# Transformer decoder layer with retention, cross-attention and a gated feed-forward block

A Trainium2 kernel in Tile, and a series of changes to it. Each change is traced through the code, then its result is given.

The kernel runs a decay-masked self-attention, a cross-attention over 722 context rows plus the 100 own tokens, and a gated feed-forward block, with a normalization after each. The operands of the large products are split into a high and a low float32r part, and `mm3` sums three TensorE products in a PSUM bank; from unit 1 on, `seven` forms the gate and up projections from seven block products. Most weights pass through staging tag `wst` (three buffers) into tag `w` (four buffers), and PSUM has three `a`, four `s` and one `v` bank. In the feed-forward part `hidden` fills `hd` tiles, `down` adds one or two units at a time into `y2`, and the last units are added in two column ranges interleaved with the final normalization. Tile derives waits from tile accesses and frees a slot after its tile's last access.

## The inputs

The reference program's inputs, by name, type and shape:

~~~text
x: float32 [8, 100, 1024]
ctx_2048: float32 [8, 722, 1024]
L0_attn_Wq: float32 [1024, 1024]
L0_attn_Wk: float32 [1024, 1024]
L0_attn_Wv: float32 [1024, 2048]
L0_attn_Wg: float32 [1024, 2048]
L0_attn_Wo: float32 [2048, 1024]
L0_attn_g_norm_weight: float32 [256]
L0_xattn_wq: float32 [1024, 2048]
L0_xattn_wk: float32 [1024, 512]
L0_xattn_wv: float32 [1024, 512]
L0_xattn_wo: float32 [2048, 1024]
L0_xattn_wk_ctx: float32 [1024, 512]
L0_xattn_wv_ctx: float32 [1024, 512]
L0_xattn_q_norm_w: float32 [128]
L0_xattn_k_norm_w: float32 [128]
L0_ffn_w_gate: float32 [4096, 1024]
L0_ffn_w_up: float32 [4096, 1024]
L0_ffn_w_down: float32 [1024, 4096]
~~~

## The kernel

This version passes the check below.

~~~python
import math
import concourse.bass as bass
import concourse.tile as tile
from concourse import bass_isa, mybir
from concourse.masks import make_identity
from concourse._compat import with_exitstack
F32 = mybir.dt.float32
FR = mybir.dt.float32r
AF = mybir.ActivationFunctionType
ALU = mybir.AluOpType
PSUM = bass.MemoryType.PSUM
DRAM = bass.MemoryType.DRAM
RED = bass_isa.ReduceOp
P = 128
B, T, D = 8, 100, 1024
NB = 4
N = NB * T
KT = D // P
QT = KT // 2
SC, SH = 722, 362
SN = [SH, SC - SH]
NC = 7
ORDER = (6, 5, 0, 1, 2, 3, 4)
C5 = SC - 5 * P
R6 = SC + T - 6 * P
T6 = T - R6
N6 = 4 * R6
NH1 = 8
NKV = 4
NHID = 32
GRP = 4
UNITS = NHID // 2
NE = 7
LAST = 3
CUT = 5 * T
NEG = -1.0e30
LN_EXP = "natural_log_exp_and_others"
@with_exitstack
def decoder_layer(ctx, tc, xT, cT, w1, wo1, w2, wo2, wc, w3, wd, gw, qw, kw, trig, dec, mask, out):
    nc = tc.nc
    def sbuf(name, bufs, side=None):
        return tc.tile_pool(name=name, bufs=bufs, side=side, reuse_waits="tile")
    cp = ctx.enter_context(sbuf("const", 1))
    wp = ctx.enter_context(sbuf("wp", 1))
    dr = ctx.enter_context(tc.tile_pool(name="dr", bufs=1, space=DRAM))
    ps = ctx.enter_context(tc.tile_pool(name="ps", bufs=1, space=PSUM))
    banks = {"a": 3, "s": 4, "v": 1}
    def bank(tag):
        return ps.tile([P, 512], F32, tag=tag, name=tag, bufs=banks[tag])
    def f32(ap):
        return ap.bitcast(F32)
    def bt(ap):
        return ap.rearrange("p (b t) -> p b t", b=NB)
    def split(dst, src):
        split2(dst[:, 0], dst[:, 1], src)
    def split2(hi, lo, src):
        nc.scalar.copy(hi, src)
        nc.vector.tensor_tensor(lo, src, f32(hi), ALU.subtract)
    def load_w(src, w=None):
        st = wp.tile([P, KT * P], F32, tag="wst", name="wst", bufs=3)
        nc.sync.dma_start(out=st, in_=src)
        if w is None:
            w = wp.tile([P, 2, KT * P], FR, tag="w", name="w", bufs=4)
        split(w, st)
        return w
    def load_ws(i):
        w = wp.tile([P, 2, KT * P], FR, tag="w", name="w", bufs=4)
        nc.sync.dma_start(out=f32(w), in_=f32(wcd[i]))
        return w
    def mm3(acc, lh, ll, rh, rl, start, stop):
        nc.tensor.matmul(acc, lh, rh, start=start, stop=False)
        nc.tensor.matmul(acc, lh, rl, start=False, stop=False)
        nc.tensor.matmul(acc, ll, rh, start=False, stop=stop)
    def mmw(acc, w, k, rh, rl, start, stop):
        c = slice(k * P, (k + 1) * P)
        mm3(acc, w[:, 0, c], w[:, 1, c], rh, rl, start, stop)
    turn = [0]
    def acc_tag():
        turn[0] += 1
        return "aaasss"[turn[0] % 6]
    def proj(w, z, n=N, tag="a"):
        acc = bank(tag)[:, :n]
        for k in range(KT):
            t = z[k // QT]
            mmw(acc, w, k, t[:, 0, k % QT, :n], t[:, 1, k % QT, :n], k == 0, k == KT - 1)
        return acc
    def ln_exp():
        tc.keep_in_program_order(nc.scalar.preload_act_table_set(LN_EXP))
    def inv_root(pool, ss, eps, n=N):
        r = pool.tile([P, n], F32, tag="r0", name="r0")
        nc.scalar.activation(r, ss, AF.Ln, bias=eps)
        nc.scalar.activation(r, r, AF.Exp, scale=-0.5)
        q = pool.tile([P, n], F32, tag="r1", name="r1")
        nc.scalar.activation(q, r, AF.Square)
        nc.vector.scalar_tensor_tensor(q, ss, eps, q, ALU.add, ALU.mult)
        nc.vector.scalar_tensor_tensor(q, q, 3.0, r, ALU.subtract, ALU.mult)
        return q
    def all_red(pool, x, tag, op=RED.add):
        y = pool.tile([P, N], F32, tag=tag, name=tag)
        nc.gpsimd.partition_all_reduce(y, x, P, op)
        return y
    def rope(pool, acc, cosw, sinw, tag="t1"):
        t1 = pool.tile([P, N], F32, tag=tag, name=tag)
        t2 = pool.tile([P, N], F32, tag="t2", name="t2")
        a = bt(acc)
        h = P // 2
        nc.vector.tensor_tensor(bt(t1), a, cosw[:, None, :].to_broadcast([P, NB, T]), ALU.mult)
        nc.vector.tensor_tensor(bt(t2[0:h]), a[h:P], sinw[h:P, None, :].to_broadcast([h, NB, T]), ALU.mult)
        nc.vector.tensor_tensor(bt(t2[h:P]), a[0:h], sinw[0:h, None, :].to_broadcast([h, NB, T]), ALU.mult)
        nc.vector.tensor_tensor(t1, t1, t2, ALU.add)
        return t1
    def tokens_first(pool, acc):
        vt = pool.tile([P, N], F32, tag="vt", name="vt", bufs=1)
        nc.scalar.copy(vt, acc)
        tr = bank("s")
        for b in range(NB):
            nc.tensor.transpose(tr[0:T, b * P:(b + 1) * P], vt[:, b * T:(b + 1) * T], ident)
        return tr[0:T]
    o1d = dr.tile([NH1, P, 2, 2, 2, N], FR, name="o1d")
    qd = dr.tile([NKV, 4, P, B, 2, T], FR, name="qd")
    kd = dr.tile([NKV, P, B, 2, T], FR, name="kd")
    vd = dr.tile([NKV, T, B, 2, P], FR, name="vd")
    o2d = dr.tile([B, P, NKV, 4, 2, T], FR, name="o2d")
    zd = dr.tile([2, P, KT, N], F32, name="zd")
    zd2 = dr.tile([2, P, KT, N], F32, name="zd2")
    wcd = dr.tile([2 * NKV, P, 2, KT * P], FR, name="wcd")
    bigpool = sbuf("big", 2 * KT // QT)
    bp = bigpool.__enter__()
    def big(shape):
        return bp.tile(shape, FR, tag="big", name="big")
    ident = cp.tile([P, P], F32, name="ident")
    make_identity(nc, ident)
    onem = cp.tile([P, P], F32, name="onem")
    nc.vector.memset(onem, 1.0 / D)
    onem7 = cp.tile([P, P], F32, name="onem7")
    nc.vector.memset(onem7, 1.0 / (D - P))
    def const(v, name):
        t = cp.tile([P, 1], F32, name=name)
        nc.vector.memset(t, v)
        return t
    eps_ln = const(1e-5, "eps_ln")
    eps_o = const(256e-5, "eps_o")
    eps_k = const(128e-6, "eps_k")
    rks = []
    for i in range(2):
        rk = cp.tile([P, 6], F32, name=f"rk{i}")
        nc.vector.memset(rk, 1.0)
        rks.append(rk)
    msk = cp.tile([P, 2, T], F32, name="msk")
    wts = cp.tile([P, 4], F32, name="wts")
    gws = cp.tile([P, 2], F32, name="gws")
    kws = cp.tile([P, 1], F32, name="kws")
    tq = cp.tile([P, 2, T], F32, name="tq")
    tk = cp.tile([P, 2, T], F32, name="tk")
    def load_constants(p):
        trg = p.tile([P, 4, T], F32, name="trg", bufs=1)
        dcy = p.tile([T, NH1, T], F32, name="dcy", bufs=1)
        nc.sync.dma_start(out=trg, in_=trig)
        nc.sync.dma_start(out=dcy, in_=dec)
        nc.sync.dma_start(out=msk, in_=mask)
        nc.sync.dma_start(out=wts[:, 0:2], in_=gw)
        nc.sync.dma_start(out=wts[:, 2:3], in_=qw)
        nc.sync.dma_start(out=wts[:, 3:4], in_=kw)
        nc.vector.tensor_scalar(gws, wts[:, 0:2], -8.0, None, ALU.mult)
        nc.vector.tensor_scalar(kws, wts[:, 3:4], -0.5 * math.sqrt(P), None, ALU.mult)
        nc.vector.tensor_scalar(tq, trg[:, 2:4], wts[:, 2:3], None, ALU.mult)
        nc.vector.tensor_scalar(tk, trg[:, 2:4], wts[:, 3:4], None, ALU.mult)
        return trg, dcy
    def out_proj(half, w, load_o, res, yp, ybufs, p, make_z, dst, after=None):
        og = load_o(half)
        y = yp.tile([P, KT, N], F32, tag="y", name="y", bufs=ybufs)
        s1 = p.tile([P, N], F32, tag="s1", name="s1", bufs=2)
        first = 4 if half == 0 else 1
        for ms in [range(first)] + [[m] for m in range(first, KT)]:
            accs = [bank(("aaasaaaa", "sssaaass")[half][m])[:, :N] for m in ms]
            for c in range(2):
                for m, acc in zip(ms, accs):
                    wt = load_w(w[m, c])
                    for k in range(KT):
                        kt = c * KT + k
                        rh, rl = og(kt)
                        a = acc if len(rh.shape) == 2 else bt(acc)
                        mmw(a, wt, k, rh, rl, kt == 0, kt == 2 * KT - 1)
            for m, acc in zip(ms, accs):
                rs = yp.tile([P, N], F32, tag="rs", name="rs", bufs=2)
                nc.sync.dma_start(out=rs, in_=res[half, :, m])
                if half == 1 and m == KT - 1:
                    early = norm_early(y, s1, onem7, p, KT - 1)
                    nc.vector.tensor_tensor(rs, rs, early[0], ALU.subtract)
                nc.vector.tensor_tensor(y[:, m], acc, rs, ALU.add)
                if half == 0 or m < KT - 1:
                    add_up(s1, y, m)
        z = make_z(half)
        if half == 0:
            norm(y, s1, p, lambda m: dst[half, :, m], z)
        else:
            norm_late(y, early, p, KT - 1, lambda m: dst[half, :, m], z)
        if after is not None:
            after(half, y)
        return z
    def add_up(s1, y, m):
        if m > 0:
            nc.vector.tensor_tensor(s1, y[:, 0] if m == 1 else s1, y[:, m], ALU.add)
    def squares(y, p, ms):
        s2 = None
        for m in ms:
            sq = p.tile([P, y.shape[2]], F32, tag="sq", name="sq", bufs=2)
            nc.scalar.activation(sq, y[:, m], AF.Square)
            if s2 is None:
                s2 = sq
            else:
                s3 = p.tile([P, y.shape[2]], F32, tag="s2", name="s2", bufs=2)
                nc.vector.tensor_tensor(s3, s2, sq, ALU.add)
                s2 = s3
        return s2
    def scaled(y, r, dst, z=None):
        for m in range(KT):
            nc.vector.scalar_tensor_tensor(y[:, m], y[:, m], -0.5, r, ALU.mult, ALU.mult)
            if z is not None:
                split(z[m // QT][:, :, m % QT], y[:, m])
            nc.sync.dma_start(out=dst(m), in_=y[:, m])
    def norm(y, s1, p, dst, z=None):
        n = y.shape[2]
        mean = bank("s")[:, :n]
        nc.tensor.matmul(mean, onem, s1, start=True, stop=True)
        for m in range(KT):
            nc.vector.tensor_tensor(y[:, m], y[:, m], mean, ALU.subtract)
        var = bank("v")[:, :n]
        nc.tensor.matmul(var, onem, squares(y, p, range(KT)), start=True, stop=True)
        vs = p.tile([P, n], F32, tag="vs", name="vs")
        nc.scalar.copy(vs, var)
        r = inv_root(p, vs, eps_ln, n)
        scaled(y, r, dst, z)
    def norm_early(y, s1, ones, p, ne):
        n = y.shape[2]
        mean = bank("s")[:, :n]
        nc.tensor.matmul(mean, ones, s1, start=True, stop=True)
        for m in range(ne):
            nc.vector.tensor_tensor(y[:, m], y[:, m], mean, ALU.subtract)
        var = bank("v")[:, :n]
        nc.tensor.matmul(var, onem, squares(y, p, range(ne)), start=True, stop=False)
        return mean, var
    def norm_late(y, early, p, ne, dst, z=None):
        n = y.shape[2]
        late = range(ne, KT)
        delta = bank("s")[:, :n]
        for m in late:
            nc.tensor.matmul(delta, onem, y[:, m], start=m == ne, stop=m == KT - 1)
        for m in late:
            nc.tensor.matmul(early[1], onem, squares(y, p, [m]), start=False, stop=m == KT - 1)
        vs = p.tile([P, n], F32, tag="vs", name="vs")
        nc.scalar.activation(vs, delta, AF.Square)
        nc.vector.tensor_tensor(vs, early[1], vs, ALU.subtract)
        r = inv_root(p, vs, eps_ln, n)
        for m in range(KT):
            nc.vector.tensor_tensor(y[:, m], y[:, m], delta, ALU.subtract)
        scaled(y, r, dst, z)
    with sbuf("l1", 2) as p:
        x = []
        for half in range(2):
            z = [big([P, 2, QT, N]) for _ in range(2)]
            if half == 0:
                w0 = load_w(w1[0, 0])
            for k in range(0, KT, 2):
                xs = p.tile([P, 2, N], F32, tag="xs", name="xs", bufs=4)
                nc.sync.dma_start(out=xs, in_=xT[half, :, k:k + 2])
                for i in range(2):
                    split(z[k // QT][:, :, k % QT + i], xs[:, i])
            if half == 0:
                trg, dcy = load_constants(p)
            x.append(z)
        for h in range(NH1):
            qk = [[None, None], [None, None]]
            for i in range(2):
                w = w0 if h == 0 and i == 0 else load_w(w1[h, i])
                for half in range(2):
                    t = rope(p, proj(w, x[half]), trg[:, 2 * i], trg[:, 2 * i + 1], f"qk{i}")
                    qk[i][half] = t
            v = [[None, None], [None, None]]
            for blk in range(2):
                w = load_w(w1[h, 2 + blk])
                for half in range(2):
                    tr = tokens_first(p, proj(w, x[half]))
                    vv = p.tile([T, NB * P], F32, tag=f"v{blk}", name="vv")
                    nc.scalar.copy(vv, tr)
                    v[half][blk] = vv
            oo, sq = [[None, None], [None, None]], [[None, None], [None, None]]
            for half in range(2):
                q, k = qk[0][half], qk[1][half]
                pf = p.tile([T, NB, T], F32, tag="pf", name="pf")
                s = bt(bank("v")[0:T, :N])
                for b in range(NB):
                    e = slice(b * T, (b + 1) * T)
                    nc.tensor.matmul(s[:, b], k[:, e], q[:, e], start=True, stop=True)
                nc.vector.tensor_tensor(pf, s, dcy[:, h, None, :].to_broadcast([T, NB, T]), ALU.mult)
                for blk in range(2):
                    vv = v[half][blk]
                    ot = p.tile([P, N], F32, tag=f"ot{blk}", name="ot")
                    o = bank("s")[:, :N]
                    for b in range(NB):
                        nc.tensor.matmul(bt(o)[:, b], vv[:, b * P:(b + 1) * P], pf[:, b], start=True, stop=True)
                    nc.scalar.copy(ot, o)
                    s_ = p.tile([P, N], F32, tag=f"sq{blk}", name="sq")
                    nc.scalar.activation(s_, ot, AF.Square)
                    oo[half][blk] = ot
                    sq[half][blk] = s_
                nc.vector.tensor_tensor(sq[half][0], sq[half][0], sq[half][1], ALU.add)
            w = load_w(wc[h])
            nc.sync.dma_start(out=f32(wcd[h]), in_=f32(w))
            wg = [load_w(w1[h, 4 + blk]) for blk in range(2)]
            g = [[None, None], [None, None]]
            for half in range(2):
                for blk in range(2):
                    gs = p.tile([P, N], F32, tag=f"g{blk}", name="gs")
                    nc.scalar.activation(gs, proj(wg[blk], x[half]), AF.Silu)
                    g[half][blk] = gs
            ln_exp()
            for half in range(2):
                r = inv_root(p, all_red(p, sq[half][0], "ss"), eps_o)
                for blk in range(2):
                    t = oo[half][blk]
                    nc.vector.scalar_tensor_tensor(t, t, gws[:, blk:blk + 1], r, ALU.mult, ALU.mult)
                    nc.vector.tensor_tensor(t, t, g[half][blk], ALU.mult)
                    of = p.tile([P, 2, N], FR, tag="of", name="of")
                    split(of, t)
                    nc.sync.dma_start(out=f32(o1d[h, :, half, blk]), in_=f32(of))
    def load_o1(half):
        t = [big([P, 2, 2, 2, N]) for _ in range(4)]
        for h in range(NH1):
            nc.sync.dma_start(out=f32(t[h // 2][:, h % 2]), in_=f32(o1d[h, :, half]))
        return lambda k: (t[k // 4][:, k // 2 % 2, k % 2, 0], t[k // 4][:, k // 2 % 2, k % 2, 1])
    z1pool = sbuf("z1", 4)
    z1p = z1pool.__enter__()
    with sbuf("ln1", 1) as p:
        z1 = [out_proj(half, wo1, load_o1, xT, p, 2, p, lambda _: [z1p.tile([P, 2, QT, N], FR, tag="z", name="z")
                                                                 for _ in range(2)], zd) for half in range(2)]
    kapool = sbuf("ka", 2, "right")
    ka = kapool.__enter__()
    with sbuf("l2", 2) as p:
        for kv in range(NKV):
            for i0, i1 in ((0, 4), (4, 6)) if kv == 0 else ((0, 2), (2, 4), (4, 6)):
                ws = [load_w(w2[kv, i]) for i in range(i0, i1)]
                for half in range(2):
                    bs = slice(half * NB, (half + 1) * NB)
                    for i in range(i0, i1):
                        acc = proj(ws[i - i0], z1[half], tag=acc_tag())
                        if i == 5:
                            tr = tokens_first(p, acc).rearrange("p (b d) -> p b d", b=NB)
                            vs = p.tile([T, NB, 2, P], FR, tag="vs", name="vs", bufs=1)
                            split2(vs[:, :, 0], vs[:, :, 1], tr)
                            nc.sync.dma_start(out=f32(vd[kv, :, bs]), in_=f32(vs))
                            continue
                        sq = p.tile([P, N], F32, tag="sq", name="sq")
                        nc.scalar.activation(sq, acc, AF.Square)
                        ss = all_red(p, sq, "ss")
                        tb = tq if i < 4 else tk
                        t = rope(p, acc, tb[:, 0], tb[:, 1])
                        r = inv_root(p, ss, eps_k)
                        nc.vector.scalar_tensor_tensor(
                            t, t, -0.5 if i < 4 else -0.5 * math.sqrt(P), r, ALU.mult, ALU.mult)
                        d = p.tile([P, NB, 2, T], FR, tag="d", name="d", bufs=3)
                        split2(d[:, :, 0], d[:, :, 1], bt(t))
                        nc.sync.dma_start(out=f32(qd[kv, i, :, bs] if i < 4 else kd[kv, :, bs]), in_=f32(d))
    z1pool.__exit__(None, None, None)
    y2pool = sbuf("y2", 1)
    y2p = y2pool.__enter__()
    with sbuf("cx", 2) as p, sbuf("c1", 1) as p1:
        for b in range(B):
            cz = []
            for hf in range(2):
                n = SN[hf]
                z = [big([P, 2, QT, SH]) for _ in range(2)]
                for k in range(0, KT, 2):
                    cs = wp.tile([P, KT * P], F32, tag="wst", name="cs", bufs=3)
                    cs = cs[:, :2 * n].rearrange("p (k n) -> p k n", k=2)
                    nc.sync.dma_start(out=cs, in_=cT[b, :, k:k + 2, hf * SH:hf * SH + n])
                    split(z[k // QT][:, :, k % QT:k % QT + 2, :n], cs)
                cz.append(z)
            for kv in range(NKV):
                kall = ka.tile([P, 2, SC + T], FR, tag="kall", name="kall")
                nc.sync.dma_start(out=f32(kall[:, :, SC:]), in_=f32(kd[kv, :, b]))
                vall = p.tile([P, NC, 2, P], FR, tag="vall", name="vall")
                nc.sync.dma_start(out=f32(vall[C5:P, 5]), in_=f32(vd[kv, 0:P - C5, b]))
                nc.sync.dma_start(out=f32(vall[0:R6, 6]), in_=f32(vd[kv, P - C5:T, b]))
                q = p.tile([P, 4, 2, T], FR, tag="q", name="q")
                nc.sync.dma_start(out=f32(q).rearrange("p h l t -> p h (l t)"),
                                  in_=f32(qd[kv, :, :, b]).rearrange("h p l t -> p h (l t)"))
                wk, wv = load_ws(2 * kv), load_ws(2 * kv + 1)
                sq = ka.tile([P, SC], F32, tag="ksq", name="ksq", bufs=1)
                ss = ka.tile([P, 6 * P], F32, tag="kss", name="kss", bufs=1)
                nc.gpsimd.memset(ss[:, SC:], 1.0)
                for hf in range(2):
                    n, at = SN[hf], slice(hf * SH, hf * SH + SN[hf])
                    acc = proj(wk, cz[hf], n)
                    nc.scalar.activation(sq[:, at], acc, AF.Square)
                    nc.gpsimd.partition_all_reduce(ss[:, at], sq[:, at], P, RED.add)
                    nc.scalar.activation(kall[:, 0, at], acc, AF.Copy, scale=kws)
                    nc.vector.scalar_tensor_tensor(kall[:, 1, at], acc, kws, f32(kall[:, 0, at]), ALU.mult, ALU.subtract)
                vt = p.tile([P, SC], F32, bufs=1, tag="cvt", name="cvt")
                for hf in range(2):
                    nc.scalar.copy(vt[:, hf * SH:hf * SH + SN[hf]], proj(wv, cz[hf], SN[hf]))
                for c0, c1, rows in ((0, 3, P), (3, 5, P), (5, 6, C5)):
                    tr = bank("s")
                    for c in range(c0, c1):
                        nc.tensor.transpose(tr[0:rows, (c - c0) * P:(c - c0 + 1) * P], vt[:, c * P:c * P + rows], ident)
                    src = tr[0:rows, 0:(c1 - c0) * P].rearrange("p (c d) -> p c d", d=P)
                    split2(vall[0:rows, c0:c1, 0], vall[0:rows, c0:c1, 1], src)
                row = dr.tile([6, P], F32, tag="row", name="row", bufs=2)
                nc.sync.dma_start(out=row.rearrange("c p -> (c p)")[None, :], in_=ss[0:1])
                rr = p.tile([P, 6], F32, tag="rr", name="rr")
                with nc.allow_non_contiguous_dma("a row turned into a column"):
                    nc.sync.dma_start(out=rr, in_=row.rearrange("c p -> p c"))
                r0 = p.tile([P, 6], F32, tag="rr0", name="rr0")
                nc.scalar.activation(r0, rr, AF.Ln, bias=eps_k)
                nc.scalar.activation(r0, r0, AF.Exp, scale=-0.5)
                r1 = p.tile([P, 6], F32, tag="rr1", name="rr1")
                nc.vector.tensor_tensor(r1, r0, r0, ALU.mult)
                nc.vector.scalar_tensor_tensor(r1, rr, eps_k, r1, ALU.add, ALU.mult)
                rk = rks[kv % 2]
                nc.vector.scalar_tensor_tensor(rk[:, 0:5], r1[:, 0:5], 3.0, r0[:, 0:5], ALU.subtract, ALU.mult)
                nc.vector.scalar_tensor_tensor(rk[0:C5, 5:6], r1[0:C5, 5:6], 3.0, r0[0:C5, 5:6], ALU.subtract, ALU.mult)
                s = p1.tile([P, NC, N], F32, tag="s", name="s")
                mx = p.tile([P, N], F32, tag="mx", name="mx")
                def part(ap, c):
                    ap = bt(ap)
                    return ap[0:R6, :, T6:] if c == 6 else ap
                for j, c in enumerate(ORDER):
                    rows, n, t0 = (R6, N6, T6) if c == 6 else (P, N, 0)
                    sp = bank("s")[0:rows, :n]
                    kh, kl = (kall[:, i, c * P:c * P + rows] for i in range(2))
                    mm3(bt(sp), kh, kl, q[:, :, 0, t0:], q[:, :, 1, t0:], True, True)
                    sc = s[0:rows, j, :n]
                    if c >= 5:
                        nc.vector.scalar_tensor_tensor(
                            bt(sc), bt(sp), rk[:, 5:6] if c == 5 else 1.0,
                            msk[0:rows, c - 5, None, t0:].to_broadcast([rows, 4, T - t0]), ALU.mult, ALU.add)
                    else:
                        nc.scalar.activation(sc, sp, AF.Copy, scale=rk[:, c:c + 1])
                        nc.vector.tensor_tensor(mx, s[:, 1] if j == 2 else mx, sc, ALU.max)
                    if j == 2:
                        m6 = part(mx, 6)
                        nc.vector.tensor_tensor(m6, m6, bt(s[0:R6, 0, :N6]), ALU.max)
                mb = all_red(p, mx, "mb", RED.max)
                ph = p1.tile([P, NC, N], FR, tag="ph", name="ph")
                pl = p1.tile([P, NC, N], FR, tag="pl", name="pl")
                sm = p.tile([P, N], F32, tag="mx", name="sm")
                for j0, j1 in ((0, 1), (1, 3), (3, 5), (5, 7)):
                    if j0 == 0:
                        e = s[0:R6, 0, :N6]
                        nc.vector.tensor_tensor(bt(e), bt(e), part(mb, 6), ALU.subtract)
                        hl = ph[0:R6, 0, :N6], pl[0:R6, 0, :N6]
                    else:
                        e = s[:, j0:j1]
                        nc.vector.tensor_tensor(e, e, mb[:, None, :].to_broadcast([P, j1 - j0, N]), ALU.subtract)
                        hl = ph[:, j0:j1], pl[:, j0:j1]
                    nc.scalar.activation(e, e, AF.Exp)
                    split2(*hl, e)
                    for j in range(max(j0, 2), j1):
                        nc.vector.tensor_tensor(sm, s[:, 1] if j == 2 else sm, s[:, j], ALU.add)
                    if j0 == 1:
                        s6 = part(sm, 6)
                        nc.vector.tensor_tensor(s6, s6, bt(s[0:R6, 0, :N6]), ALU.add)
                sb = all_red(p, sm, "mb")
                ov = bank("v")[:, :N]
                for j in (1, 0, 2, 3, 4, 5, 6):
                    c = ORDER[j]
                    rows, n = (R6, N6) if c == 6 else (P, N)
                    o = bt(ov)[:, :, T6:] if c == 6 else bt(ov)
                    mm3(o, vall[0:rows, c, 0], vall[0:rows, c, 1], bt(ph[0:rows, j, :n]), bt(pl[0:rows, j, :n]),
                        j == 1, j == NC - 1)
                r = p.tile([P, N], F32, bufs=1, tag="r0", name="r0")
                nc.scalar.activation(r, sb, AF.Ln)
                nc.scalar.activation(r, r, AF.Exp, scale=-1.0)
                nc.vector.tensor_tensor(sb, sb, r, ALU.mult)
                nc.vector.scalar_tensor_tensor(r, sb, 2.0, r, ALU.subtract, ALU.mult)
                of = p.tile([P, N], F32, bufs=1, tag="ofs", name="ofs")
                nc.vector.scalar_tensor_tensor(of, ov, -1.0, r, ALU.mult, ALU.mult)
                oh = p.tile([P, 4, 2, T], FR, bufs=1, tag="oh", name="oh")
                split2(oh[:, :, 0], oh[:, :, 1], bt(of))
                nc.sync.dma_start(out=f32(o2d[b, :, kv]), in_=f32(oh))
    def load_o2(half):
        t = [big([P, NB, 4, 2, T]) for _ in range(NKV)]
        for g in range(NKV):
            nc.sync.dma_start(
                out=f32(t[g]).rearrange("p b h l t -> p b (h l t)"),
                in_=f32(o2d[half * NB:(half + 1) * NB, :, g]).rearrange("b p h l t -> p b (h l t)"))
        return lambda k: (t[k // 4][:, :, k % 4, 0], t[k // 4][:, :, k % 4, 1])
    kapool.__exit__(None, None, None)
    fp = ctx.enter_context(sbuf("fp", 1, "right"))
    z2pool = sbuf("z2", 1, "right")
    z2p = z2pool.__enter__()
    zb, ys = {}, []
    def z_tile(name):
        return z2p.tile([P, 2, QT, N], FR, tag=name, name=name)
    def temp(bufs=8):
        return fp.tile([P, N], F32, tag="s", name="s", bufs=bufs)
    zz = fp.tile([P, 2, 2, QT, N], FR, tag="y2", name="zz")
    def make_z2(half):
        if half == 0:
            return [z_tile("b11"), zz[:, 0]]
        return [zz[:, 1], z_tile("b22")]
    def mix(dst, pairs):
        for j, (a, b, op) in enumerate(pairs):
            if not isinstance(a, bass.AP):
                rs = y2p.tile([P, N], F32, tag="rs", name="rs", bufs=2)
                nc.sync.dma_start(out=rs, in_=zd2[0, :, a])
                a = rs
            t = y2p.tile([P, N], F32, tag="mix", name="mix")
            nc.vector.tensor_tensor(t, a, b, op)
            split(dst[:, :, j], t)
    def after2(half, y):
        ys.append(y)
        if half == 0:
            zb["b21-b11"] = z_tile("b21-b11")
            mix(zb["b21-b11"], [(y[:, QT + j], y[:, j], ALU.subtract) for j in range(QT)])
    def mix_all(y):
        js = range(QT)
        for name, pairs in (("b11+b22", [(j, y[:, QT + j], ALU.add) for j in js]),
                            ("b12-b22", [(y[:, j], y[:, QT + j], ALU.subtract) for j in js]),
                            ("b21+b22", [(QT + j, y[:, QT + j], ALU.add) for j in js]),
                            ("b11+b12", [(j, y[:, j], ALU.add) for j in js])):
            zb[name] = big([P, 2, QT, N])
            mix(zb[name], pairs)
    with sbuf("lnp2", 1) as p:
        z2 = [out_proj(half, wo2, load_o2, zd, y2p, 1, p, make_z2, zd2, after2) for half in range(2)]
    zb["b11"], zb["b22"] = z2[0][0], z2[1][1]
    ring = [0]
    def next_bank():
        ring[0] += 1
        return bank("aaassssv"[ring[0] % 8])[:, :N]
    H = QT * P
    def load_raw(src):
        st = wp.tile([P, KT * P], F32, tag="wst", name="wst", bufs=3)
        nc.sync.dma_start(out=st, in_=src)
        return st
    def w_pair(*ops):
        w = wp.tile([P, 2, KT * P], FR, tag="w", name="w", bufs=4)
        for c, (x, y, op, keep) in enumerate(ops):
            t = x
            if y is not None:
                t = fp.tile([P, H], F32, tag="as", name="as") if keep else x
                nc.vector.tensor_tensor(t, x, y, op)
            e = slice(c * H, (c + 1) * H)
            split2(w[:, 0, e], w[:, 1, e], t)
        return w
    def first_pair(i, part, r1=None):
        r1 = load_raw(w3[i + 1, part]) if r1 is None else r1
        a21, a22 = r1[:, :H], r1[:, H:]
        return w_pair((a21, a22, ALU.add, True), (a22, None, None, True))
    def seven(i, part, t0=None):
        r0, r1 = load_raw(w3[i, part]), load_raw(w3[i + 1, part])
        a11, a12, a21, a22 = r0[:, :H], r0[:, H:], r1[:, :H], r1[:, H:]
        t0 = first_pair(i, part, r1) if t0 is None else t0
        t1 = w_pair((a11, a22, ALU.add, True), (a11, None, None, True))
        t2 = w_pair((a12, a22, ALU.subtract, True), (a21, a11, ALU.subtract, False))
        t3 = w_pair((a11, a12, ALU.add, False))
        def prod(w, c, z):
            acc = next_bank()
            for k in range(QT):
                e = slice(c * H + k * P, c * H + (k + 1) * P)
                mm3(acc, w[:, 0, e], w[:, 1, e], zb[z][:, 0, k], zb[z][:, 1, k], k == 0, k == QT - 1)
            return acc
        def copied(acc):
            t = temp()
            nc.scalar.copy(t, acc)
            return t
        def add(t, x, y, op=ALU.add):
            nc.vector.tensor_tensor(t, x, y, op)
        s2 = copied(prod(t0, 0, "b11"))
        s4 = copied(prod(t0, 1, "b21-b11"))
        add(s2, s2, s4)
        s1 = copied(prod(t1, 0, "b11+b22"))
        add(s1, s1, s4)
        add(s4, s1, s2, ALU.subtract)
        s3 = copied(prod(t1, 1, "b12-b22"))
        add(s4, s4, s3)
        add(s1, s1, prod(t2, 0, "b21+b22"))
        add(s4, s4, prod(t2, 1, "b11+b12"))
        m5 = prod(t3, 0, "b22")
        add(s1, s1, m5, ALU.subtract)
        add(s3, s3, m5)
        return s1, s3, s2, s4
    ws = [[load_w(w3[i, part]) for part in range(2)] for i in range(2)]
    gs = []
    for half in range(2):
        for i in range(2):
            ag, au = (proj(w, z2[half], tag=acc_tag()) for w in ws[i])
            t = temp()
            nc.scalar.activation(t, ag, AF.Silu)
            nc.vector.tensor_tensor(t, t, au, ALU.mult)
            gs.append(t)
    t0s = [first_pair(2, part) for part in range(2)]
    mix_all(ys[1])
    y2pool.__exit__(None, None, None)
    with sbuf("ff", 1) as p:
        def new_hid():
            return [p.tile([P, 2, 2 * N], FR, tag="hd", name="hd", bufs=4) for _ in range(2)]
        def gate(i, t0=None):
            g = seven(i, 0, t0)
            for t in g:
                nc.scalar.activation(t, t, AF.Silu)
            return g
        def hidden(i, g, t0=None, make=new_hid):
            u = seven(i, 1, t0)
            hid = make()
            for n, (a, b) in enumerate(zip(g, u)):
                nc.vector.tensor_tensor(a, a, b, ALU.mult)
                split(hid[n // 2][:, :, n % 2 * N:(n % 2 + 1) * N], a)
            return hid
        def load_wd(u, mq, w=None):
            return load_w(wd[u, mq], w)
        def into_y2(ws, hid, m, a, e):
            acc = bank(acc_tag())[:, :e - a]
            for k, h in enumerate(hid):
                mmw(acc, ws[k // 2], m % QT * 2 + k % 2, h[:, 0, a:e], h[:, 1, a:e], k == 0, k == len(hid) - 1)
            nc.vector.tensor_tensor(y2[:, m, a:e], y2[:, m, a:e], acc, ALU.add)
        def down(units, hid):
            for mq in range(2):
                ws = [load_wd(u, mq) for u in units]
                for m in range(mq * QT, (mq + 1) * QT):
                    for half in range(2):
                        into_y2(ws, hid, m, half * N, (half + 1) * N)
        hid = new_hid()
        for n, t in enumerate(gs):
            split(hid[n % 2][:, :, n // 2 * N:(n // 2 + 1) * N], t)
        y2 = fp.tile([P, KT, 2 * N], F32, tag="y2", name="y2")
        for half in range(2):
            nc.sync.dma_start(out=y2[:, :, half * N:(half + 1) * N], in_=zd2[half])
        g = gate(2, t0s[0])
        hid += hidden(2, g, t0s[1])
        units = [0, 1]
        for u in range(2, UNITS - 1):
            g = gate(2 * u)
            if len(units) == 2 or u == UNITS - LAST:
                down(units, hid)
                units, hid = [], []
            hid += hidden(2 * u, g)
            units.append(u)
        def last_hid():
            z2pool.__exit__(None, None, None)
            lp = ctx.enter_context(sbuf("last", 1, "right"))
            return [lp.tile([P, 2, 2 * N], FR, tag=f"hd{i}", name="hd") for i in range(2)]
        g = gate(2 * UNITS - 2)
        hid += hidden(2 * UNITS - 2, g, make=last_hid)
        units.append(UNITS - 1)
        ln_exp()
        ws = [[load_wd(u, 0) for u in units], [load_wd(u, 1, big([P, 2, QT * N])[:, :, :KT * P]) for u in units]]
        with sbuf("ln3", 2, "right") as lnp:
            ones6 = lnp.tile([P, P], F32, tag="ones6", name="ones6", bufs=1)
            nc.vector.memset(ones6, 1.0 / (NE * P))
            for a, e in ((0, CUT), (CUT, 2 * N)):
                s1 = lnp.tile([P, e - a], F32, tag="s1", name="s1", bufs=2)
                y = y2[:, :, a:e]
                for m in range(KT):
                    if a > 0 and m >= NE:
                        if m == NE:
                            early = norm_early(y, s1, ones6, lnp, NE)
                        nc.vector.tensor_tensor(y[:, m], y[:, m], early[0], ALU.subtract)
                    into_y2(ws[m // QT], hid, m, a, e)
                    if a == 0 or m < NE:
                        add_up(s1, y, m)
                if a == 0:
                    norm(y, s1, lnp, lambda m: out[:, m, a:e])
                else:
                    norm_late(y, early, lnp, NE, lambda m: out[:, m, a:e])
    bigpool.__exit__(None, None, None)
def _chunks(w, n):
    import numpy as np
    K, M = w.shape
    a = w.reshape(K // (n * P), n, P, M // P, P)
    return np.ascontiguousarray(a.transpose(3, 0, 2, 1, 4)).reshape(M // P, K // (n * P), P, n * P)
def _constants():
    import numpy as np
    inv = 1.0 / 10000.0 ** (np.arange(0, P, 2, dtype=np.float32) / np.float32(P))
    fr = np.arange(T, dtype=np.float32)[:, None] * inv.astype(np.float32)[None, :]
    cos, sin = np.cos(fr).T, np.sin(fr).T
    c = np.concatenate([cos, cos], 0)
    s = np.concatenate([sin, -sin], 0)
    sc = np.float32(P ** -0.5)
    trig = np.stack([c * sc, s * sc, c, s], 1).astype(np.float32)
    gamma = 1.0 - np.exp2(-5.0 - np.arange(NH1, dtype=np.float64))
    i = np.arange(T)
    diff = i[None, :] - i[:, None]
    d = np.where(diff[None] >= 0, np.exp2(np.log2(gamma)[:, None, None] * np.maximum(diff, 0)[None]), 0.0)
    dec = np.ascontiguousarray(d.transpose(1, 0, 2)).astype(np.float32)
    own = np.where(diff < 0, np.float32(NEG), np.float32(0.0)).astype(np.float32)
    mask = np.zeros((P, 2, T), np.float32)
    mask[C5:, 0] = own[:P - C5]
    mask[:R6, 1] = own[P - C5:]
    return trig, dec, mask
def kernel(**inputs):
    import numpy as np
    import concourse.bacc as bacc
    from concourse.bass_utils import run_bass_kernel_spmd as run
    a = {k: np.asarray(v) for k, v in inputs.items()}
    xT = a["x"].reshape(2, N, KT, P).transpose(0, 3, 2, 1)
    cT = a["ctx_2048"].reshape(B, SC, KT, P).transpose(0, 3, 2, 1)
    q, k, v, g = (_chunks(a["L0_attn_W" + c], KT)[:, 0] for c in "qkvg")
    w1 = np.concatenate([q[:, None], k[:, None], v.reshape(NH1, 2, P, -1), g.reshape(NH1, 2, P, -1)], 1)
    wo1 = _chunks(a["L0_attn_Wo"], KT)
    q, k, v = (_chunks(a["L0_xattn_w" + c], KT)[:, 0] for c in "qkv")
    w2 = np.concatenate([q.reshape(NKV, 4, P, -1), k[:, None], v[:, None]], 1)
    wo2 = _chunks(a["L0_xattn_wo"], KT)
    k, v = (_chunks(a["L0_xattn_w%s_ctx" % c], KT)[:, 0] for c in "kv")
    wc = np.stack([k, v], 1).reshape(2 * NKV, P, -1)
    g, u = (_chunks(a["L0_ffn_w_" + c].T, KT)[:, 0] for c in ("gate", "up"))
    w3 = np.stack([g, u], 1)
    wd = _chunks(a["L0_ffn_w_down"].T, 2).reshape(2, QT, UNITS, P, 2 * P).transpose(2, 0, 3, 1, 4)
    wd = wd.reshape(UNITS, 2, P, KT * P)
    gw = a["L0_attn_g_norm_weight"].reshape(2, P).T
    qw = a["L0_xattn_q_norm_w"].reshape(P, 1)
    kw = a["L0_xattn_k_norm_w"].reshape(P, 1)
    trig, dec, mask = _constants()
    ins = dict(xT=xT, cT=cT, w1=w1, wo1=wo1, w2=w2, wo2=wo2, wc=wc, w3=w3, wd=wd, gw=gw, qw=qw, kw=kw,
               trig=trig, dec=dec, mask=mask)
    nc = bacc.Bacc("TRN2", target_bir_lowering=False, num_devices=1)
    arrays, args = {}, []
    for name, arr in ins.items():
        arr = np.ascontiguousarray(arr)
        arrays["in_" + name] = arr
        args.append(nc.dram_tensor("in_" + name, arr.shape, mybir.dt.from_np(arr.dtype), kind="ExternalInput").ap())
    args.append(nc.dram_tensor("out_y", (P, KT, 2 * N), F32, kind="ExternalOutput").ap())
    with tile.TileContext(nc, schedule_with_timeline_sim=True) as tc:
        decoder_layer(tc, *args)
    r = run(nc, [arrays], core_ids=[0])
    y = np.asarray(r.results[0]["out_y"])
    return np.ascontiguousarray(y.reshape(P, KT, B, T).transpose(2, 3, 1, 0)).reshape(B, T, D)
~~~

## The check

Each version is built for the chip and then run in the instruction-level simulator with its race detector on. The run must end, and the outputs must be finite and agree with the reference within bounds. A version can fail by a data race (a PSUM bank conflict among them), a semaphore race, a deadlock, NaN or inf, wrong values, a read of memory that it has not written, or a refusal by the build. The simulator fills memory that was never written with NaN and refuses most reads of bytes that still belong to an earlier tile. Tile gives a tile its slot at its first write; tiles of one tag take their slots in the order in which the code first writes them, while other ready work may be reordered; a deadlock over slots is found when the kernel is built.

## Change 1, to the kernel above

~~~diff
--- before.py
+++ after.py
@@ -56,11 +56,10 @@
     def split2(hi, lo, src):
         nc.scalar.copy(hi, src)
         nc.vector.tensor_tensor(lo, src, f32(hi), ALU.subtract)
-    def load_w(src, w=None):
+    def load_w(src):
         st = wp.tile([P, KT * P], F32, tag="wst", name="wst", bufs=3)
         nc.sync.dma_start(out=st, in_=src)
-        if w is None:
-            w = wp.tile([P, 2, KT * P], FR, tag="w", name="w", bufs=4)
+        w = wp.tile([P, 2, KT * P], FR, tag="w", name="w", bufs=4)
         split(w, st)
         return w
     def load_ws(i):
@@ -607,8 +606,8 @@
                 nc.vector.tensor_tensor(a, a, b, ALU.mult)
                 split(hid[n // 2][:, :, n % 2 * N:(n % 2 + 1) * N], a)
             return hid
-        def load_wd(u, mq, w=None):
-            return load_w(wd[u, mq], w)
+        def load_wd(u, mq):
+            return load_w(wd[u, mq])
         def into_y2(ws, hid, m, a, e):
             acc = bank(acc_tag())[:, :e - a]
             for k, h in enumerate(hid):
@@ -631,7 +630,7 @@
         units = [0, 1]
         for u in range(2, UNITS - 1):
             g = gate(2 * u)
-            if len(units) == 2 or u == UNITS - LAST:
+            if len(units) == 2 or u == UNITS - LAST + 1:
                 down(units, hid)
                 units, hid = [], []
             hid += hidden(2 * u, g)
@@ -644,7 +643,7 @@
         hid += hidden(2 * UNITS - 2, g, make=last_hid)
         units.append(UNITS - 1)
         ln_exp()
-        ws = [[load_wd(u, 0) for u in units], [load_wd(u, 1, big([P, 2, QT * N])[:, :, :KT * P]) for u in units]]
+        ws = [[load_wd(u, mq) for u in units] for mq in range(2)]
         with sbuf("ln3", 2, "right") as lnp:
             ones6 = lnp.tile([P, P], F32, tag="ones6", name="ones6", bufs=1)
             nc.vector.memset(ones6, 1.0 / (NE * P))
~~~

The final down-projection weights now all come from tag `w`, `load_w` and `load_wd` lose their destination argument, and the forced `down` call moves to `u == UNITS - LAST + 1`. Two things are to be checked: whether the tiles that `ws` holds through both column ranges fit the four `w` buffers, and whether each unit's `hid` tiles are consumed exactly once within the four `hd` buffers.

`for u in range(2, UNITS - 1)` runs u = 2 to 14 with `units` starting as `[0, 1]`. The `if` fires at u = 2, 4, ..., 14; at 14 both of its conditions hold, because `units` is `[12, 13]`. The loop therefore leaves `[14]`, which becomes `[14, 15]`, and `ws` holds 2 x 2 = 4 tiles of tag `w`. Their predecessors `t0` to `t3` in the last `seven` end with products that read nothing of `ws`. Four tiles meet four buffers and can stay through columns 0 to 500 and 500 to 800. Each `wst` tile is free once `split` has read it.

Each `hidden` adds two `hd` tiles, and `down` stands before `hidden(2 * u, g)`, so at most four are live. Seven `down` calls take units 0 to 13 in pairs. Unit 14 keeps two `hd` tiles, and unit 15 gets `hd0` and `hd1` from pool `last`. In the closing `into_y2`, k runs 0 to 3 and `ws[k // 2]` picks unit 14 twice, then unit 15 twice. Every unit reaches each `y2` column exactly once.

Verdict: it passes the check.

Result: the version passed the check.

## Change 2, on top of change 1

~~~diff
--- before.py
+++ after.py
@@ -30,7 +30,7 @@
 NHID = 32
 GRP = 4
 UNITS = NHID // 2
-NE = 7
+NE = 6
 LAST = 3
 CUT = 5 * T
 NEG = -1.0e30
@@ -630,7 +630,7 @@
         units = [0, 1]
         for u in range(2, UNITS - 1):
             g = gate(2 * u)
-            if len(units) == 2 or u == UNITS - LAST + 1:
+            if len(units) == 2 or u == UNITS - LAST:
                 down(units, hid)
                 units, hid = [], []
             hid += hidden(2 * u, g)
~~~

The change sets `NE` to 6, so two blocks fall to `norm_late` in the second column range, and moves the forced `down` call back to `u == UNITS - LAST`. Two things are to be checked: whether `norm_early` and `norm_late` together give the full mean and variance with two late blocks, and whether all tiles in the final `ws` can hold `w` buffers until their last reads.

With `NE = 6`, `s1` sums blocks 0 to 5 and `ones6` holds 1/768. After the subtraction in `norm_early` those blocks sum to zero, and blocks 6 and 7 are shifted by the same `early[0]`. `delta` starts at m = 6 and stops at m = 7, giving the remaining mean over 1024; `early[1]` receives all eight squares, and `delta` squared is taken off. The statistics are complete.

`UNITS - LAST` is 13. `down` takes `[10, 11]` at u = 12 and `[12]` at u = 13, so `units` ends as `[13, 14, 15]` and `ws` asks for six `w` tiles. `ws[0]` and `ws[1][0]` take the four slots; `ws[1][1]` waits. `ws[0]` is last read in the second column range.

In the first range, blocks 4 to 7 stop at k = 2 for `ws[1][1]`. `acc_tag` has been called 48 + 8 + 7 x 16 = 168 times, so blocks 5, 6, 7 hold all three `a` banks. Second-range blocks 0 to 2 use tag `s`, behind `mean` in `norm`, which needs block 7; block 3 needs an `a` bank. Neither `ws[0]` nor `ws[1][0]`, which second-range blocks 4 to 7 read, is released, and the circle closes.

Verdict: it deadlocks.

Result: the version deadlocked.

~~~text
DeadlockException: Deadlock detected!
Tile w_23787 (needed by I-23788, InstTensorCopy from kernel.py::57) is waiting for a slot of tag 'w' (without tag= or offset=, a tile's tag is its name) of pool 'wp' (bufs=4); all of that tag's slots are held by w_23767, w_23772, w_23777, w_23782.
Tile a_24098 (needed by I-24099, InstMatmult from kernel.py::70) is waiting for a slot of tag 'a' (without tag= or offset=, a tile's tag is its name) of pool 'ps' (bufs=3); all of that tag's slots are held by a_23905, a_23926, a_23947.
If the tiles on a line above must be live at the same time, raise bufs= for their tag or give some of them another tag.
  line 722, in kernel: with tile.TileContext(nc, schedule_with_timeline_sim=True) as tc:
~~~

## Change 3, to the kernel above

~~~diff
--- before.py
+++ after.py
@@ -30,7 +30,7 @@
 NHID = 32
 GRP = 4
 UNITS = NHID // 2
-NE = 7
+NE = 6
 LAST = 3
 CUT = 5 * T
 NEG = -1.0e30
~~~

The change lowers `NE` from 7 to 6, so the last normalization's second column range takes its early statistics from six blocks and handles two late. Two things are to be checked: whether the banks behind `early` keep their contents through the `into_y2` calls for both late blocks, and whether the `delta` and `early[1]` accumulations in `norm_late` add each late block exactly once.

`early[0]` is a tile of tag `s`, whose last reader is the subtraction at m = 7, ahead of that block's `into_y2`. `acc_tag` was called 168 times before the two column ranges, so the second range's blocks 6 and 7 are calls 183 and 184, both tag `s`. `mean`, these two accumulators and `delta` are four tiles on four `s` banks. `early[1]` sits in the one `v` bank, after the first range's `var` was copied to `vs`; `acc_tag` yields only `a` or `s`. Both banks keep their contents.

`late` is 6 and 7. `delta` has `start=m == ne` at 6 and `stop` at 7, one matmul each. `early[1]` was opened in `norm_early` with `start=True, stop=False` on the squares of blocks 0 to 5; `norm_late` adds one matmul per late block with `start=False`. The Trainium skill's PSUM page states that such a matmul adds where the written bit is set and that a starting matmul clears only its own bank. Each tile is a whole bank, so the interleaved groups leave those bits alone, and each block counts once.

Verdict: it passes the check.

Result: the version passed the check.

## Change 4, on top of change 3

~~~diff
--- before.py
+++ after.py
@@ -644,7 +644,7 @@
         hid += hidden(2 * UNITS - 2, g, make=last_hid)
         units.append(UNITS - 1)
         ln_exp()
-        ws = [[load_wd(u, 0) for u in units], [load_wd(u, 1, big([P, 2, QT * N])[:, :, :KT * P]) for u in units]]
+        ws = [[load_wd(u, mq) for u in units] for mq in range(2)]
         with sbuf("ln3", 2, "right") as lnp:
             ones6 = lnp.tile([P, P], F32, tag="ones6", name="ones6", bufs=1)
             nc.vector.memset(ones6, 1.0 / (NE * P))
~~~

The change loads every final down-projection weight through `load_wd(u, mq)` into tag `w`, where the `mq` 1 weights previously went into `big` tiles. Two things are to be checked: whether `ws[m // QT][k // 2]` still selects the weights matching each `hid` tile, and whether the weight tiles live across both column ranges can all obtain slots among the four `w` buffers.

`units` leaves the loop as `[13, 14]`, since `down` is forced at u = 13 with `[12]`, and gains 15. `hid` lists two tiles per unit in that order, and each row of `ws` lists units 13, 14, 15, so `k // 2` for k = 0 to 5 picks the right unit, and `m // QT` the right `mq`. The selection holds.

`load_wd(u, mq)` leaves its third argument `None`, so `load_w` makes six tiles of tag `w`, which has four buffers. The three of `ws[0]` and `ws[1][0]` fill them. The `split` into `ws[1][1]` then waits for a release, but `ws[0]` is read again by blocks 0 to 3 of the second column range, and `ws[1][0]` by blocks 4 to 7.

First-range blocks 4 to 7 run k = 0, 1 and stop at k = 2, which reads `ws[1][1]`. After 168 earlier `acc_tag` calls, blocks 5, 6, 7 occupy the three `a` banks. In the second range, blocks 0 to 2 have tag `s` and come after `mean` in `norm`, whose `s1` needs first-range block 7; block 3 has tag `a`. Nothing can free a `w` slot.

Verdict: it deadlocks.

Result: the version deadlocked.

~~~text
DeadlockException: Deadlock detected!
Tile w_23787 (needed by I-23788, InstTensorCopy from kernel.py::57) is waiting for a slot of tag 'w' (without tag= or offset=, a tile's tag is its name) of pool 'wp' (bufs=4); all of that tag's slots are held by w_23767, w_23772, w_23777, w_23782.
Tile a_24098 (needed by I-24099, InstMatmult from kernel.py::71) is waiting for a slot of tag 'a' (without tag= or offset=, a tile's tag is its name) of pool 'ps' (bufs=3); all of that tag's slots are held by a_23905, a_23926, a_23947.
If the tiles on a line above must be live at the same time, raise bufs= for their tag or give some of them another tag.
  line 723, in kernel: with tile.TileContext(nc, schedule_with_timeline_sim=True) as tc:
~~~
